# Moving the boundary between the mixer steps run before and after the expert phase (STEPS_A) and the sync-engine waits that follow it

A Trainium2 kernel in raw Bass, reviewed for correctness before it was run.

## The reference

~~~python
import numpy as np
import jax
import jax.numpy as jnp
def _softmax(x, axis=-1):
    return jax.nn.softmax(x, axis=axis)
def _gelu(x):
    return jax.nn.gelu(x, approximate=True)
def _silu(x):
    return jax.nn.silu(x)
def _sigmoid(x):
    return jax.nn.sigmoid(x)
def _layernorm(x, axis=-1, eps=1e-05):
    m = jnp.mean(x, axis=axis, keepdims=True)
    v = jnp.var(x, axis=axis, keepdims=True)
    return (x - m) / jnp.sqrt(v + eps)
def _scatter_add(tgt, idx, src, axis=0):
    return tgt.at[idx].add(src)
def _segment_sum(src, seg, n):
    return jax.ops.segment_sum(src, seg, n)
kernel_name = 'mk_prb_d1_jaxref_r8_c88366'
def setup_inputs(seed: int=0):
    np.random.seed(seed)
    _w = jnp.asarray
    def _L0_attn_setup():
        import jax, jax.numpy as jnp
        import numpy as np
        import math
        H = 128
        S = 16
        K = 4
        INNER = 2 * H
        BATCH, L = (2, 512)
        def _linrec_combine(c1, c2):
            a1, b1 = c1
            a2, b2 = c2
            return (a1 * a2, a2 * b1 + b2)
        key = jax.random.key(seed)
        ks = jax.random.split(key, 8)
        x = jax.random.normal(ks[0], (BATCH, L, H), dtype=jnp.float32)
        W_in = jax.random.normal(ks[1], (2 * INNER, H), dtype=jnp.float32) * 0.02
        conv_w = jax.random.normal(ks[2], (INNER, 1, K), dtype=jnp.float32) * 0.1
        conv_b = jnp.zeros((INNER,), dtype=jnp.float32)
        W_x = jax.random.normal(ks[3], (2 * S + INNER, INNER), dtype=jnp.float32) * 0.02
        W_dt = jax.random.normal(ks[4], (INNER, INNER), dtype=jnp.float32) * 0.02
        u = jax.random.uniform(ks[5], (INNER,), dtype=jnp.float32)
        b_dt = jnp.exp(u * (math.log(0.1) - math.log(0.001)) + math.log(0.001))
        A_log = jnp.log(jnp.broadcast_to(jnp.arange(1, S + 1, dtype=jnp.float32), (INNER, S)))
        D = jnp.ones((INNER,), dtype=jnp.float32)
        W_out = jax.random.normal(ks[6], (H, INNER), dtype=jnp.float32) * 0.02
        return {'x': x, 'W_in': W_in, 'conv_w': conv_w, 'conv_b': conv_b, 'W_x': W_x, 'W_dt': W_dt, 'b_dt': b_dt, 'A_log': A_log, 'D': D, 'W_out': W_out}
    _L0_attn_in = _L0_attn_setup()
    def _L0_ffn_setup():
        import jax, jax.numpy as jnp
        import numpy as np
        B, S, D = (4, 256, 128)
        E, H, TOP_K = (8, 256, 2)
        key = jax.random.key(seed)
        k_x, k_g, k_w1, k_w2, k_w3 = jax.random.split(key, 5)
        s_d = 1.0 / np.sqrt(D)
        s_h = 1.0 / np.sqrt(H)
        return {'x': jax.random.normal(k_x, (B, S, D), dtype=jnp.float32), 'w_gate': jax.random.normal(k_g, (D, E), dtype=jnp.float32) * s_d, 'w1': jax.random.normal(k_w1, (E, D, H), dtype=jnp.float32) * s_d, 'w3': jax.random.normal(k_w3, (E, D, H), dtype=jnp.float32) * s_d, 'w2': jax.random.normal(k_w2, (E, H, D), dtype=jnp.float32) * s_h}
    _L0_ffn_in = _L0_ffn_setup()
    _d = {'L0_attn_x': _L0_attn_in['x'], 'L0_attn_W_in': _L0_attn_in['W_in'], 'L0_attn_conv_w': _L0_attn_in['conv_w'], 'L0_attn_conv_b': _L0_attn_in['conv_b'], 'L0_attn_W_x': _L0_attn_in['W_x'], 'L0_attn_W_dt': _L0_attn_in['W_dt'], 'L0_attn_b_dt': _L0_attn_in['b_dt'], 'L0_attn_A_log': _L0_attn_in['A_log'], 'L0_attn_D': _L0_attn_in['D'], 'L0_attn_W_out': _L0_attn_in['W_out'], 'L0_ffn_w_gate': _L0_ffn_in['w_gate'], 'L0_ffn_w1': _L0_ffn_in['w1'], 'L0_ffn_w3': _L0_ffn_in['w3'], 'L0_ffn_w2': _L0_ffn_in['w2']}
    _x0 = _d['L0_attn_x']
    _d['L0_attn_x'] = jax.random.normal(jax.random.fold_in(jax.random.key(seed), 1), (32, 256, 128), dtype=_x0.dtype)
    del _x0
    return _d
def reference(L0_attn_x, L0_attn_W_in, L0_attn_conv_w, L0_attn_conv_b, L0_attn_W_x, L0_attn_W_dt, L0_attn_b_dt, L0_attn_A_log, L0_attn_D, L0_attn_W_out, L0_ffn_w_gate, L0_ffn_w1, L0_ffn_w3, L0_ffn_w2):
    def _L0_attn_ref(x, W_in, conv_w, conv_b, W_x, W_dt, b_dt, A_log, D, W_out):
        import jax, jax.numpy as jnp
        import numpy as np
        import math
        H = 128
        S = 16
        K = 4
        INNER = 2 * H
        BATCH, L = (2, 512)
        def _linrec_combine(c1, c2):
            a1, b1 = c1
            a2, b2 = c2
            return (a1 * a2, a2 * b1 + b2)
        xz = jnp.einsum('blh,ih->bli', x, W_in)
        x_proj, z = jnp.split(xz, 2, axis=-1)
        xc = jnp.transpose(x_proj, (0, 2, 1))
        xc = jax.lax.conv_general_dilated(xc, conv_w, window_strides=(1,), padding=[(K - 1, 0)], dimension_numbers=('NCH', 'OIH', 'NCH'), feature_group_count=INNER)
        xc = xc + conv_b[None, :, None]
        x_conv = jax.nn.silu(jnp.transpose(xc, (0, 2, 1)))
        x_ssm = jnp.einsum('bli,oi->blo', x_conv, W_x)
        Bm = x_ssm[..., :S]
        Cm = x_ssm[..., S:2 * S]
        dt_in = x_ssm[..., 2 * S:]
        dt = jax.nn.softplus(jnp.einsum('bli,oi->blo', dt_in, W_dt) + b_dt)
        alpha = jax.nn.sigmoid(dt * 0.1)
        B_gate = jax.nn.sigmoid(jnp.mean(Bm, axis=-1, keepdims=True))
        gated = (1.0 - alpha) * B_gate * x_conv
        alpha_c = jnp.clip(alpha, 0.01, 0.99)
        _, h = jax.lax.associative_scan(_linrec_combine, (alpha_c, gated), axis=1)
        C_gate = jax.nn.sigmoid(jnp.mean(Cm, axis=-1, keepdims=True))
        y = h * C_gate + D * x_conv
        y = y * jax.nn.silu(z)
        out = jnp.einsum('bli,hi->blh', y, W_out)
        return out
    def _L0_ffn_ref(x, w_gate, w1, w3, w2):
        import jax, jax.numpy as jnp
        import numpy as np
        B, S, D = (4, 256, 128)
        E, H, TOP_K = (8, 256, 2)
        bsz, seq_len, embed_dim = x.shape
        xt = x.reshape(-1, embed_dim)
        T = xt.shape[0]
        logits = xt @ w_gate
        top_logits, sel = jax.lax.top_k(logits, TOP_K)
        probs = jax.nn.softmax(top_logits, axis=-1).astype(x.dtype)
        h = jax.nn.silu(jnp.einsum('td,edh->eth', xt, w1)) * jnp.einsum('td,edh->eth', xt, w3)
        y = jnp.einsum('eth,ehd->etd', h, w2)
        t_idx = jnp.arange(T)
        yk = y[sel.T, t_idx[None, :], :]
        out = jnp.einsum('ktd,tk->td', yk, probs)
        return out.reshape(bsz, seq_len, embed_dim)
    x = L0_attn_x
    xn = _layernorm(x, axis=-1)
    x = x + _L0_attn_ref(xn, L0_attn_W_in, L0_attn_conv_w, L0_attn_conv_b, L0_attn_W_x, L0_attn_W_dt, L0_attn_b_dt, L0_attn_A_log, L0_attn_D, L0_attn_W_out) + _L0_ffn_ref(xn, L0_ffn_w_gate, L0_ffn_w1, L0_ffn_w3, L0_ffn_w2)
    return x
_drawn_inputs = setup_inputs
def setup_inputs(seed=0):
    import zlib
    import numpy as np
    out = dict(_drawn_inputs(seed))
    spreads = {'L0_attn_conv_b': (0.0, 0.8), 'L0_attn_D': (1.0, 0.6)}
    factors = {'L0_attn_W_in': 8.0,
     'L0_attn_conv_w': 8.0,
     'L0_attn_W_x': 8.0,
     'L0_attn_W_dt': 8.0,
     'L0_attn_b_dt': 8.0,
     'L0_attn_W_out': 8.0}
    for name, (base, spread) in spreads.items():
        noise = np.random.default_rng([zlib.crc32(name.encode()), seed]).standard_normal(out[name].shape)
        drawn = base * np.exp(spread * noise) if base else spread * noise
        out[name] = jnp.asarray(drawn.astype(out[name].dtype))
    for name, factor in factors.items():
        out[name] = (out[name] * factor).astype(out[name].dtype)
    return out
~~~

## The kernel before

This version passed the check below.

Parts that the change does not touch are left out, as marked.

~~~python
import concourse.bass as bass
from concourse import mybir
from contextlib import ExitStack
F32 = mybir.dt.float32
F32R = mybir.dt.float32r
I32 = mybir.dt.int32
U32 = mybir.dt.uint32
ALU = mybir.AluOpType
ACT = mybir.ActivationFunctionType
AX_X = mybir.AxisListType.X
P = 128
BATCH, SEQ, D = 32, 256, 128
TOKENS = BATCH * SEQ
TILES = TOKENS // P
GROUP = 512
GROUPS = TOKENS // GROUP
GT = GROUP // P
SPG = GROUP // SEQ
INNER, STATE, TAPS = 256, 16, 4
HALVES = INNER // P
EXPERTS, HID, TOP_K = 8, 256, 2
SLOTS = 512
PAIRS = TOKENS * TOP_K
SUB = SLOTS // 2
FULL = PAIRS // SLOTS - 1
MIXED = EXPERTS // 2
MOE_TILES = FULL + MIXED + 1
HALF = MOE_TILES - 1
ENTRIES = FULL + 2 * MIXED + 1
BINS = 2 * EXPERTS
STEPS_T = TOKENS // SUB
NONE = 1000.0
EPS = 1e-5
QUARTERS = 4
FILLED = 16 * 2 * GT
QT = TILES // QUARTERS
OWN, SHARE, HOME = D, D + 2, D + 4
ROW = D + 5
STEPS_A = 12
EXP_CAP = 40.0
SLOT3 = 3
REGION = TOKENS + SLOTS
CHUNKS = ((0, 1), (1, 1), (2, 2))
ROWS_V = (1, 10, 12, 13, 15)
ROWS_A = tuple(g for g in range(GROUPS) if g not in ROWS_V)
BLOCK = 2 * GT
BLOCKS = TILES // BLOCK
STORED = (STEPS_A - 2) // 2
SUMS = ((6, 7, 0, 1), (2, 3, 4, 5))
EARLY = (6, 7)
STORES = (5, 6)
OUTS = 8
CHAIN = 7
def block_kernel(nc, x, W_in, conv_w, conv_b, W_x, W_dt, b_dt, A_log, D_skip, W_out,
                 w_gate, w1, w3, w2, out):
    xs_dram = nc.dram_tensor("moe_in", (EXPERTS * REGION, ROW), F32, kind="Internal").ap()
    yt_dram = nc.dram_tensor("moe_out", (PAIRS, D), F32, kind="Internal").ap()
    ctx = ExitStack()
    with ctx:
        def sb(name, shape, dt=F32):
            return ctx.enter_context(nc.sbuf_tensor(name, shape, dt))
        def pb(name):
            return ctx.enter_context(nc.psum_tensor(name, [P, 2 * GROUP], F32))
        def sem(name):
            return ctx.enter_context(nc.semaphore(name))
        xacc = sb("xacc", [P, TILES, D])
        xnT = sb("xnT", [P, TOKENS])
        xn = sb("xn", [P, TILES * ROW])
        xn_row = xn[:, :].rearrange("p (t r) -> p t r", r=ROW)
        WinT = sb("WinT", [P, 2 * INNER])
        Wc = sb("Wc", [P, HALVES, INNER])
        WgB = sb("WgB", [P, 4, P])
        WoT = sb("WoT", [P, HALVES, D])
        cw = sb("cw", [P, HALVES, TAPS])
        cb = sb("cb", [P, HALVES])
        bdt = sb("bdt", [P, HALVES])
        dsk = sb("dsk", [P, HALVES])
        dsk8 = sb("dsk8", [P, HALVES])
        wg = sb("wg", [P, EXPERTS])
        ident = sb("ident", [P, P])
        slot_u = sb("slot_u", [P, TOP_K, TILES], U32)
        eid_i = sb("eid_i", [P, ENTRIES], I32)
        src_i = sb("src_i", [P, ENTRIES], I32)
        dst_u = sb("dst_u", [P, MOE_TILES, GT], U32)
        pad_i = sb("pad_i", [P, EXPERTS], I32)
        nbdt = sb("nbdt", [P, HALVES])
        bdt05 = sb("bdt05", [P, HALVES])
        sf = sb("sf", [P, TOP_K, TILES])
        zrow = sb("zrow", [P, 1, ROW])
        tile_r = sb("tile_r", [P, ENTRIES])
        mine = sb("mine", [P, GT, TOP_K])
        part = sb("part", [P, GT, TOP_K])
        slot_p = sb("slot_p", [P, 2, GT])
        acc = sb("acc", [P, HALVES, GROUP])
        xc = sb("xc", [P, SLOT3, HALVES, GROUP])
        sz = sb("sz", [P, SLOT3, HALVES, GROUP])
        ebuf = sb("ebuf", [P, HALVES, GROUP])
        th = sb("th", [P, HALVES, GROUP])
        al = sb("al", [P, HALVES, GROUP])
        gbuf = sb("gbuf", [P, HALVES, GROUP])
        hbuf = sb("hbuf", [P, HALVES, GROUP])
        Wtap = sb("Wtap", [P, TAPS, P])
        y2 = sb("y2", [P, HALVES, GROUP])
        thg = sb("thg", [P, SLOT3, 2, GROUP])
        whi = sb("whi", [P, 2, 2 * HID], F32R)
        wlo = sb("wlo", [P, 2, 2 * HID], F32R)
        whix = sb("whix", [P, 2 * HID], F32R)
        wlox = sb("wlox", [P, 2 * HID], F32R)
        xhi = sb("xhi", [P, 2, SLOTS], F32R)
        xlo = sb("xlo", [P, 2, SLOTS], F32R)
        def in_xn(at, n):
            return xn[:, at:at + n]
        spent = OUTS * GROUP
        w13 = [xnT[:, spent + 512 * b:spent + 512 * (b + 1)] for b in range(2)]
        w2b = [xnT[:, spent + 1024 + 256 * b:spent + 1024 + 256 * (b + 1)] for b in range(2)]
        xs = [in_xn(1536 + GT * ROW * b, GT * ROW).rearrange("p (j r) -> p j r", j=GT) for b in range(2)]
        sil = in_xn(2600, 1024)
        w13x = [in_xn(5672 + 512 * m, 512) for m in range(MIXED)]
        w2x = [in_xn(7720 + 256 * m, 256) for m in range(MIXED - 1)] + [in_xn(0, 256)]
        hid = [in_xn(3624 + 1024 * b, 1024) for b in range(2)]
        yo = [xnT[:, GROUP * b:GROUP * (b + 1)].rearrange("p (j d) -> p j d", j=GT) for b in range(OUTS)]
        def flat(t):
            return t.rearrange("p a b -> p (a b)")
        win_raw = flat(acc[:, :, :])[:, 0:512].rearrange("p (a b) -> p a b", a=4)
        wdt_raw = flat(acc[:, :, :])[:, 512:1024].rearrange("p (a b) -> p a b", a=2)
        wx_raw = flat(ebuf[:, :, :])[:, 0:512].rearrange("p (a b) -> p a b", a=2)
        wxB = ebuf[0:STATE, 1, 0:256]
        wxC = ebuf[0:STATE, 1, 256:512]
        tap_raw = sz[:, 0, 0, :].rearrange("p (k d) -> p k d", k=TAPS)
        wo_raw = flat(th[:, :, :])[:, 0:256]
        wdtT = flat(th[:, :, :])[:, 512:1024].rearrange("p (a b) -> p a b", a=2)
        inv16 = th[0:STATE, 0, 256:256 + P]
        ones_pp = flat(al[:, :, :])[:, 0:128]
        tri = flat(al[:, :, :])[:, 128:256]
        iot = flat(al[:, :, :])[:, 256:640].bitcast(I32)
        ones64 = flat(al[:, :, :])[:, 640:704]
        thr = flat(al[:, :, :])[:, 704:704 + STEPS_T]
        skip = flat(al[:, :, :])[:, 736:736 + BINS]
        size = flat(al[:, :, :])[:, 752:752 + BINS]
        cum = flat(al[:, :, :])[:, 768:768 + BINS]
        first = flat(al[:, :, :])[:, 784:785 + BINS]
        pairs = flat(al[:, :, :])[:, 804:804 + EXPERTS]
        cap = flat(al[:, :, :])[:, 816:817]
        rev = flat(al[:, :, :])[:, 832:840]
        tix = flat(al[:, :, :])[:, 840:840 + ENTRIES]
        nte = flat(al[:, :, :])[:, 896:904]
        reg0 = flat(al[:, :, :])[:, 912:920]
        eid_f = flat(al[:, :, :])[:, 920:920 + ENTRIES]
        row_f = flat(al[:, :, :])[:, 960:960 + ENTRIES]
        pad_f = flat(al[:, :, :])[:, 1008:1016]
        st = flat(gbuf[:, :, :])[:, 0:QT * 6].rearrange("p (j s) -> p j s", s=6)
        mv = flat(gbuf[:, :, :])[:, 128:256].rearrange("p (q j s) -> p q j s", q=QUARTERS, s=2)
        var = flat(gbuf[:, :, :])[:, 256:320].rearrange("p (q j) -> p q j", q=QUARTERS)
        rst = flat(gbuf[:, :, :])[:, 320:384].rearrange("p (q j) -> p q j", q=QUARTERS)
        lnv = flat(gbuf[:, :, :])[:, 384:448].rearrange("p (q j) -> p q j", q=QUARTERS)
        nrt = flat(gbuf[:, :, :])[:, 448:448 + QT]
        rstd = sb("rstd", [P, QUARTERS, QT])
        shift = sb("shift", [P, QUARTERS, QT])
        def je(t):
            return t.rearrange("p (j e) -> p j e", e=EXPERTS)
        L = je(hbuf[:, 0, :])
        L2 = je(hbuf[:, 1, :])
        oh1, oh2 = je(thg[:, 2, 0, :]), je(thg[:, 2, 1, :])
        msk = je(y2[:, 0, :])
        tmp = je(y2[:, 1, :])
        tot = je(sz[:, 2, 0, :])
        inc = je(sz[:, 2, 1, :])
        m1 = gbuf[:, 1, 0:64]
        m2 = gbuf[:, 1, 64:128]
        c1 = gbuf[:, 1, 128:192]
        dlt = gbuf[:, 1, 320:384]
        den = gbuf[:, 1, 384:448]
        cmp_m = flat(xc[:, 2, :, :])[:, 0:EXPERTS * STEPS_T].rearrange("p (e m) -> p e m", e=EXPERTS)
        cmp_t = flat(xc[:, 2, :, :])[:, 256:256 + ENTRIES * BINS].rearrange("p (t e) -> p t e", e=BINS)
        cmp_s = flat(y2[:, :, :])[:, 0:ENTRIES * BINS].rearrange("p (t e) -> p t e", e=BINS)
        tail = flat(xc[:, 2, :, :])[:, 896:896 + ENTRIES]
        at_t = flat(xc[:, 2, :, :])[:, 936:936 + ENTRIES]
        odd = flat(xc[:, 2, :, :])[:, 976:976 + ENTRIES]
        PA, PB, PC, PD = pb("PA"), pb("PB"), pb("PC"), pb("PD")
# ... lines 180 to 208 left out
        s_xr = sem("s_xr")
        s_xp = sem("s_xp")
        s_z = sem("s_z")
        s_tap0 = sem("s_tap0")
        s_taps = sem("s_taps")
# ... lines 214 to 228 left out
        s_add = sem("s_add")
        s_w13 = [sem(f"s_w13_{b}") for b in range(2)]
        s_w2 = [sem(f"s_w2_{b}") for b in range(2)]
        s_xs = [sem(f"s_xs_{b}") for b in range(2)]
        s_ys = [sem(f"s_ys_{b}") for b in range(OUTS)]
        s_w13x = [sem(f"s_w13x_{m}") for m in range(MIXED)]
        s_w2x = [sem(f"s_w2x_{m}") for m in range(MIXED)]
        s_whi = sem("s_whi")
        s_wlo = sem("s_wlo")
        s_whix = sem("s_whix")
        s_wlox = sem("s_wlox")
        s_T = sem("s_T")
        s_xhi = sem("s_xhi")
        s_xlo = sem("s_xlo")
        s_h1 = sem("s_h1")
        s_h3 = sem("s_h3")
        s_sil = sem("s_sil")
        s_hid = sem("s_hid")
        s_y = sem("s_y")
        s_yc = sem("s_yc")
        s_mine = sem("s_mine")
        s_part = sem("s_part")
        s_ps = sem("s_ps")
        s_dst = sem("s_dst")
        s_got = [sem(f"s_got_{k}") for k in range(BLOCKS)]
        s_base = sem("s_base")
        s_store = sem("s_store")
        x_q = x.rearrange("b l d -> (b l) d").rearrange("(q j p) d -> q p j d", q=QUARTERS, p=P)
        out_t = out.rearrange("b l d -> (b l) d").rearrange("(j p) d -> p j d", p=P)
        yt_b = yt_dram.rearrange("(b k p j) d -> p b k j d", k=TOP_K, p=P, j=BLOCK)
        out_b = out.rearrange("b l d -> (b l) d").rearrange("(b p j) d -> p b j d", p=P, j=BLOCK)
        ctx.enter_context(nc.allow_non_contiguous_dma(reason="three vectors of 256 elements"))
        block = ctx.enter_context(nc.Block())
        def mixer(eng, step, first, last):
            def whole(g):
                step(g, g % SLOT3, g + 1 < GROUPS, 0 <= g < GROUPS, 1 <= g <= GROUPS, g >= 2)
            start = max(first, 2)
            for g in range(first, min(start, last)):
                whole(g)
            turns = max(min(last, GROUPS - 1) - start, 0) // SLOT3
            if turns:
                with eng.Fori(0, turns) as i:
                    for k in range(SLOT3):
                        step(i * SLOT3 + (start + k), (start + k) % SLOT3, True, True, True, True)
            for g in range(start + turns * SLOT3, last):
                whole(g)
        def logits_at(q):
            return (q + 1) % 2 * 512 + q // 2 * 256
        def rows_v(quarters):
            return sum(g < quarters * QT // GT for g in ROWS_V)
        def rows_a(quarters):
            return sum(g < quarters * QT // GT for g in ROWS_A)
        def rows_at(t, n):
            if isinstance(t, int):
                return sum(32 if FULL <= u < HALF else 16 for u in range(t % 2, t + 1, 2))
            return n * 16 + 16
        def slots(t):
            return SUB if isinstance(t, int) and t == HALF else SLOTS
        def halves(ap, t):
            n = slots(t)
            return ap if n == SLOTS else ap.rearrange("p (c s) -> p c s", c=HALVES)[:, :, 0:n]
        def is_mixed(t):
            return isinstance(t, int) and FULL <= t < HALF
        @block.sync
        def _(sp):
            for q in range(QUARTERS):
                if q == 0:
                    sp.dma_start(xacc[:, 0:QT // 2, :], x_q[q][:, 0:QT // 2]).then_inc(s_x0, 16)
                    sp.dma_start(xacc[:, QT // 2:QT, :], x_q[q][:, QT // 2:QT]).then_inc(s_x[q], 16)
                else:
                    sp.dma_start(xacc[:, q * QT:(q + 1) * QT, :], x_q[q]).then_inc(s_x[q], 16)
                if q == 0:
                    sp.dma_start(wg[:, :], w_gate).then_inc(s_wg, 16)
            sp.dma_start(win_raw, W_in.rearrange("(a p) h -> p a h", p=P)).then_inc(s_wld, 16)
            sp.dma_start(wdt_raw, W_dt.rearrange("(a p) k -> p a k", p=P)).then_inc(s_wld, 16)
            sp.dma_start(wx_raw, W_x[2 * STATE:, :].rearrange("(a p) i -> p a i", p=P)).then_inc(s_wld, 16)
            sp.dma_start(wxB, W_x[0:STATE, :]).then_inc(s_wld, 16)
            sp.dma_start(wxC, W_x[STATE:2 * STATE, :]).then_inc(s_wld, 16)
            sp.dma_start(wo_raw, W_out).then_inc(s_wld, 16)
            sp.dma_start(cw[:, :, :], conv_w.rearrange("(c p) o k -> p c (o k)", p=P)).then_inc(s_wld, 16)
            sp.dma_start(cb[:, :], conv_b.rearrange("(c p) -> p c", p=P)).then_inc(s_wld, 16)
            sp.dma_start(bdt[:, :], b_dt.rearrange("(c p) -> p c", p=P)).then_inc(s_wld, 16)
            sp.dma_start(dsk[:, :], D_skip.rearrange("(c p) -> p c", p=P)).then_inc(s_wld, 16)
            def entry(table, t, last):
                at = slice(t, t + 1) if isinstance(t, int) else bass.ds(t, 1)
                return sp.value_load(table[0:1, at], min_val=0, max_val=last)
            def load_up(t, b):
                e = entry(eid_i, t, EXPERTS - 1)
                row = entry(src_i, t, EXPERTS * REGION - SLOTS)
                sp.wait_ge(s_whi, t - 1)
                sp.wait_ge(s_wlo, t - 1)
                dst = w13[b].rearrange("p (a h) -> p a h", a=2)
                sp.dma_start(dst[:, 0, :], w1[bass.ds(e, 1)].rearrange("e d h -> d (e h)")).then_inc(s_w13[b], 16)
                sp.dma_start(dst[:, 1, :], w3[bass.ds(e, 1)].rearrange("e d h -> d (e h)")).then_inc(s_w13[b], 16)
                sp.wait_ge(s_T, t - 1)
                sp.wait_ge(s_part, t - 1)
                sp.wait_ge(s_dst, t - 1)
                sp.dma_start(xs[b],
                             xs_dram[bass.ds(row, SLOTS), :].rearrange("(j p) d -> p j d", p=P)).then_inc(s_xs[b], 16)
            def load_up_last(t, b):
                at = FULL + 2 * (t - FULL) if t >= FULL else t
                e = entry(eid_i, at, EXPERTS - 1)
                sp.wait_ge(s_whi, t - 1)
                sp.wait_ge(s_wlo, t - 1)
                dst = w13[b].rearrange("p (a h) -> p a h", a=2)
                sp.dma_start(dst[:, 0, :], w1[bass.ds(e, 1)].rearrange("e d h -> d (e h)")).then_inc(s_w13[b], 16)
                sp.dma_start(dst[:, 1, :], w3[bass.ds(e, 1)].rearrange("e d h -> d (e h)")).then_inc(s_w13[b], 16)
                parts = 2 if is_mixed(t) else 1
                n = slots(t) // parts
                for h in range(parts):
                    row = entry(src_i, at + h, EXPERTS * REGION - SLOTS)
                    if h == 0:
                        sp.wait_ge(s_T, t - 1)
                        sp.wait_ge(s_part, t - 1)
                        sp.wait_ge(s_dst, t - 1)
                    sp.dma_start(xs[b][:, h * (n // P):(h + 1) * (n // P), :],
                                 xs_dram[bass.ds(row, n), :].rearrange("(j p) d -> p j d", p=P)).then_inc(s_xs[b], 16)
                return e
            def load_down_last(t, b, e):
                sp.wait_ge(s_y, t - 1)
                sp.dma_start(w2b[b].rearrange("p (o k d) -> p o k d", o=1, k=HALVES),
                             w2[bass.ds(e, 1)].rearrange("e (k p) d -> p e k d", p=P)).then_inc(s_w2[b], 16)
            def load_down(t, b):
                e = entry(eid_i, t, EXPERTS - 1)
                sp.wait_ge(s_y, t - 1)
                sp.dma_start(w2b[b].rearrange("p (o k d) -> p o k d", o=1, k=HALVES),
                             w2[bass.ds(e, 1)].rearrange("e (k p) d -> p e k d", p=P)).then_inc(s_w2[b], 16)
            sp.wait_ge(s_eid, 1)
            sp.wait_ge(s_zrow, 1)
            for e in range(EXPERTS):
                row = entry(pad_i, e, EXPERTS * REGION - SLOTS)
                sp.dma_start(xs_dram[bass.ds(row, SLOTS), :].rearrange("(j p) d -> p j d", p=P),
                             zrow[:, :, :].broadcast_to([P, GT, ROW])).then_inc(s_fill, 16)
            sp.wait_ge(s_fill, 16 * EXPERTS)
            def store_base(k):
                sp.wait_ge(s_add, 2 * k + 3)
                at = slice(k * BLOCK, (k + 1) * BLOCK)
                sp.dma_start(out_t[:, at], xacc[:, at]).then_inc(s_base, 16)
            for k in range(STORED - 1):
                store_base(k)
            sp.wait_ge(s_xp, 12)
            sp.wait_ge(s_z, 12)
            first = []
            for t in range(2):
                e = entry(eid_i, t, EXPERTS - 1)
                first.append(entry(src_i, t, EXPERTS * REGION - SLOTS))
                dst = w13[t].rearrange("p (a h) -> p a h", a=2)
                sp.dma_start(dst[:, 0, :], w1[bass.ds(e, 1)].rearrange("e d h -> d (e h)")).then_inc(s_w13[t], 16)
                sp.dma_start(dst[:, 1, :], w3[bass.ds(e, 1)].rearrange("e d h -> d (e h)")).then_inc(s_w13[t], 16)
                sp.dma_start(w2b[t].rearrange("p (o k d) -> p o k d", o=1, k=HALVES),
                             w2[bass.ds(e, 1)].rearrange("e (k p) d -> p e k d", p=P)).then_inc(s_w2[t], 16)
            sp.wait_ge(s_scat, 16 * TOP_K * TILES)
            for t in range(2):
                sp.dma_start(xs[t], xs_dram[bass.ds(first[t], SLOTS), :].rearrange("(j p) d -> p j d", p=P)).then_inc(s_xs[t], 16)
            load_up(2, 0)
            load_up(3, 1)
            store_base(STORED - 1)
            with sp.Fori(0, (FULL - 4) // 2) as i:
                load_down(i * 2 + 2, 0)
                load_up(i * 2 + 4, 0)
                load_down(i * 2 + 3, 1)
                load_up(i * 2 + 5, 1)
            t = 2 + (FULL - 4) // 2 * 2
            load_down(t, t % 2)
            held = {t + 2: load_up_last(t + 2, t % 2)}
            load_down(t + 1, (t + 1) % 2)
            for t in range(t + 2, MOE_TILES):
                if t + 1 < MOE_TILES:
                    held[t + 1] = load_up_last(t + 1, (t + 1) % 2)
                load_down_last(t, t % 2, held[t])
            for k in STORES:
                sp.wait_ge(s_got[k], 16 * TOP_K)
                sp.wait_ge(s_add, 2 * k + 3)
                at = slice(k * BLOCK, (k + 1) * BLOCK)
                sp.dma_start(out_t[:, at], xacc[:, at]).then_inc(s_store, 16)
            last = ((TILES - BLOCK, GT), (TILES - GT, 2), (TILES - 2, 2))
            sp.wait_ge(s_got[BLOCKS - 1], 16 * TOP_K)
            for n, (j, jn) in enumerate(last):
                sp.wait_ge(s_add, GROUPS + n)
                sp.dma_start(out_t[:, j:j + jn], xacc[:, j:j + jn]).then_inc(s_store, 16)
            sp.wait_ge(s_store, 16 * (len(STORES) + len(last)))
        @block.gpsimd
        def _(gp):
            gp.memset(ident[:, :], 0.0).then_inc(s_cst, 1)
            gp.memset(tri, 0.0).then_inc(s_cst, 1)
            gp.memset(ones_pp, 1.0).then_inc(s_cst, 1)
            gp.memset(inv16, 1.0 / STATE).then_inc(s_cst, 1)
            gp.memset(ones64, 1.0).then_inc(s_cst, 1)
            gp.iota(iot[:, 0:STEPS_T], [[SUB, STEPS_T]], base=0, channel_multiplier=0).then_inc(s_cst, 1)
            gp.iota(iot[:, 128:128 + EXPERTS], [[-1, EXPERTS]], base=EXPERTS, channel_multiplier=0).then_inc(s_cst, 1)
            gp.iota(iot[:, 256:256 + FULL], [[2, FULL]], base=0, channel_multiplier=0).then_inc(s_cst, 1)
            gp.iota(iot[:, 256 + FULL:256 + ENTRIES], [[1, 2 * MIXED + 1]], base=0, channel_multiplier=0).then_inc(s_cst, 1)
            gp.iota(iot[:, 320:320 + EXPERTS], [[REGION, EXPERTS]], base=0, channel_multiplier=0).then_inc(s_cst, 1)
            gp.iota(iot[:, 136:136 + STORED * BLOCK], [[TOP_K * P * BLOCK, STORED], [P, BLOCK]], base=0,
                    channel_multiplier=1).then_inc(s_cst, 1)
            gp.iota(iot[:, 136 + STORED * BLOCK:136 + TILES], [[TOP_K * P * BLOCK, BLOCKS - STORED], [1, BLOCK]],
                    base=STORED * TOP_K * P * BLOCK, channel_multiplier=BLOCK).then_inc(s_cst, 1)
            gp.iota(iot[:, 200:201], [[0, 1]], base=PAIRS, channel_multiplier=1).then_inc(s_cst, 1)
            gp.wait_ge(s_cst, 13)
            gp.affine_select(out=ident[:, :], in_=ident[:, :], compare_op=ALU.not_equal, fill=1.0,
                             base=0, pattern=[[-1, P]], channel_multiplier=1).then_inc(s_cst, 1)
            gp.affine_select(out=tri, in_=tri, compare_op=ALU.is_ge, fill=1.0,
                             base=0, pattern=[[-1, P]], channel_multiplier=1).then_inc(s_cst, 1)
            gp.wait_ge(s_wld, 16 * 10)
            for k in range(TAPS):
                gp.tensor_scalar(tap_raw[:, k, :], win_raw[:, 0, :], cw[:, 0, k:k + 1], None, ALU.mult).then_inc(s_tapw, 1)
            for n, (q0, qn) in enumerate(CHUNKS):
                gp.wait_ge(s_slot, n + 1)
                gp.wait_ge(s_xn, rows_v(q0 + qn))
                if rows_a(q0 + qn):
                    gp.wait_ge(s_xna, rows_a(q0 + qn))
                for j in range(q0 * QT, (q0 + qn) * QT):
                    for k in range(TOP_K):
                        gp.indirect_dma_start(xs_dram, bass.IndirectOffsetOnAxis(ap=slot_u[:, k, j:j + 1], axis=0),
                                              xn_row[:, j, :], None).then_inc(s_scat, 16)
            for t in range(MOE_TILES):
                gp.wait_ge(s_dst, t + 1)
                gp.wait_ge(s_yc, t + 1)
                for j in range(slots(t) // P):
                    gp.indirect_dma_start(yt_dram, bass.IndirectOffsetOnAxis(ap=dst_u[:, t, j:j + 1], axis=0),
                                          yo[t % OUTS][:, j, :], None, bounds_check=PAIRS - 1, oob_is_err=False).then_inc(s_ys[t % OUTS], 16)
            for b in range(OUTS):
                gp.wait_ge(s_ys[b], 16 * sum(slots(t) // P for t in range(b, MOE_TILES, OUTS)))
            gp.wait_ge(s_base, 16 * STORED)
            for some in SUMS:
                for c in range(TOP_K):
                    for k in some:
                        if c:
                            gp.wait_ge(s_got[k], 16)
                        elif k >= STORED and k not in EARLY:
                            gp.wait_ge(s_add, 2 * k + 3)
                        dst = out_b[:, k] if k < STORED else xacc[:, k * BLOCK:(k + 1) * BLOCK, :]
                        gp.dma_start(dst, yt_b[:, k, c], accum_op=ALU.add,
                                     max_dma_last_dim=BLOCK * D * 4).then_inc(s_got[k], 16)
            for k in range(STORED):
                gp.wait_ge(s_got[k], 16 * TOP_K)
        @block.tensor
        def _(pe):
            def setup(r):
                if r == 0:
                    pe.wait_ge(s_wld, 16 * 10)
                    for a in range(4):
                        pe.transpose(PB[:, a * P:(a + 1) * P], win_raw[:, a, :], ident[:, :])
                    for kb in range(2):
                        for ob in range(2):
                            at = 512 + kb * 256 + ob * 128
                            last = pe.transpose(PB[:, at:at + P], wdt_raw[:, ob, kb * P:(kb + 1) * P], ident[:, :])
                elif r == 1:
                    pe.wait_ge(s_wcp, 2)
                    for ib in range(2):
                        pe.transpose(PB[:, ib * P:(ib + 1) * P], wo_raw[:, ib * P:(ib + 1) * P], ident[:, :])
                    for n, rows in enumerate((wxB, wxC)):
                        for ib in range(2):
                            at = 512 + (n * 2 + ib) * P
                            last = pe.matmul(PB[:, at:at + P], rows[:, ib * P:(ib + 1) * P], inv16, start=True, stop=True)
                else:
                    pe.wait_ge(s_wcp, 4)
                    for ib in range(2):
                        for kb in range(2):
                            last = pe.matmul(PB[:, ib * 256:(ib + 1) * 256], wx_raw[:, kb, ib * P:(ib + 1) * P],
                                             wdtT[:, kb, :], start=(kb == 0), stop=(kb == 1))
                    pe.wait_ge(s_tapw, TAPS)
                    for k in range(TAPS):
                        last = pe.transpose(PB[:, 512 + k * P:512 + (k + 1) * P], tap_raw[:, k, :], ident[:, :])
                last.then_inc(s_wtp, 1)
            pe.wait_ge(s_cst, 15)
            pe.wait_ge(s_wg, 16)
            def logits(g):
                pe.wait_ge(s_xnT, g + 1)
                q = g * GT // QT
                if q >= 2:
                    pe.wait_ge(s_lcp, q - 1)
                for j in range(GT * g, GT * g + GT):
                    at = logits_at(q) + (j - q * QT) * EXPERTS
                    last = pe.matmul(PC[:, at:at + P], xnT[:, j * P:(j + 1) * P],
                                     wg[:, :].unsqueeze(1).broadcast_to([P, P // EXPERTS, EXPERTS]),
                                     start=True, stop=True)
                last.then_inc(s_lg, 1)
            def ranks(n):
                q0, qn = CHUNKS[n]
                pe.wait_ge(s_msk, n + 1)
                m = msk[:, q0 * QT:(q0 + qn) * QT, :].rearrange("p j e -> p (j e)")
# ... lines 511 to 551 left out
            def convolved(g):
                pe.matmul(PA[:, GROUP:2 * GROUP], WinT[:, P:2 * P], source(g), start=True, stop=True).then_inc(s_xr, 1)
                pe.matmul(PA[:, SEQ:GROUP], WinT[:, 0:P], source(g, SEQ, SEQ), start=True, stop=True)
                for j in range(TAPS):
                    last = pe.matmul(PA[:, j:SEQ], Wtap[:, TAPS - 1 - j, :], source(g, 0, SEQ - j),
                                     start=(j == 0), stop=(j == TAPS - 1))
                last.then_inc(s_xp, 1)
            def mix(g, slot, a, b, c, d):
                static = isinstance(g, int)
                if a and not (static and g == STEPS_A):
                    if not (static and g + 1 < 1):
                        pe.wait_ge(s_taps, g + 1)
# ... lines 564 to 568 left out
                if a:
# ... lines 570 to 573 left out
                    for c_ in range(HALVES):
                        last = pe.matmul(PB[:, c_ * GROUP:(c_ + 1) * GROUP],
                                         WinT[:, INNER + c_ * P:INNER + (c_ + 1) * P], source(g), start=True, stop=True)
                    last.then_inc(s_z, 1)
                if b:
                    if static and g == STEPS_A:
                        pe.wait_ge(s_yc, MOE_TILES)
                    gates(g, slot, b)
# ... lines 582 to 618 left out
            pe.sem_inc(s_out, 1)
            mixer(pe, mix, 0, STEPS_A)
            def transp(t, n, b, first):
                pe.wait_ge(s_xs[b], rows_at(t, n))
# ... lines 623 to 628 left out
            def up(t, b, first):
                pe.wait_ge(s_wlo, t + 1)
                pe.wait_ge(s_xhi, t + 1)
                for m, (ps, free, done) in enumerate(((PA, s_sil, s_h1), (PB, s_hid, s_h3))):
                    if not first:
                        pe.wait_ge(free, t)
                    elif m == 0:
                        pe.wait_ge(s_taps, STEPS_A + 1)
                    else:
                        pe.wait_ge(s_sz, STEPS_A + 1)
                        pe.wait_ge(s_add, STEPS_A - 1)
                    out_c = [ps[:, c_ * SLOTS:(c_ + 1) * SLOTS] for c_ in range(HALVES)]
                    w_c = [slice(m * HID + c_ * P, m * HID + (c_ + 1) * P) for c_ in range(HALVES)]
# ... lines 642 to 667 left out
            def down(t, n, b, first):
# ... lines 669 to 681 left out
                last.then_inc(s_y, 1)
            pe.wait_ge(s_thg, STEPS_A)
            transp(0, 0, 0, True)
            up(0, 0, True)
# ... lines 686 to 704 left out
            pe.wait_ge(s_sil, MOE_TILES)
            convolved(STEPS_A)
            t = MOE_TILES - 1
            down(t, t // 2, t % 2, False)
            pe.wait_ge(s_hid, MOE_TILES)
            mixer(pe, mix, STEPS_A, GROUPS - 1)
            g = GROUPS - 1
            project(g, g % SLOT3, True)
# ... lines 713 to 725 left out
        def _(act):
# ... lines 727 to 745 left out
            def softmax_exp(n):
                q0, qn = CHUNKS[n]
                J = slice(q0 * QT, (q0 + qn) * QT)
# ... lines 749 to 803 left out
            def mix(g, slot, a, b, c, d, held=False):
# ... lines 805 to 808 left out
                def conv():
# ... lines 810 to 812 left out
                    act.activation(acc[:, 1, :], PA[:, GROUP:2 * GROUP], ACT.Identity,
                                   bias=cb[:, 1:2], scale=cw[:, 1, TAPS - 1:TAPS])
                    act.wait_ge(s_xp, g + 2)
                    if not (static and g < 2):
                        act.wait_ge(s_ch, g * CHAIN - CHAIN)
# ... lines 818 to 820 left out
                def decay():
# ... lines 822 to 831 left out
                    act.activation(al[:, :, :], th[:, :, :], ACT.Copy, bias=0.5, scale=0.5).then_inc(s_al, 1)
                if c and static and g == STEPS_A:
                    decay()
                if a:
                    conv()
                if c and not (static and g == STEPS_A):
                    decay()
                if b:
# ... lines 840 to 852 left out
                if a and not held:
                    act.wait_ge(s_z, g + 2)
                    act.activation(sz[:, nxt].rearrange("p a b -> p (a b)"), PB[:, :], ACT.Silu).then_inc(s_sz, 1)
                if b:
# ... lines 857 to 866 left out
            act.wait_ge(s_tab, 1)
            mixer(act, mix, 1, STEPS_A - 1)
            def round_w(t, n, b, first):
                act.wait_ge(s_w13[b], n * 32 + 32)
# ... lines 871 to 898 left out
            def tile_step(t, n, b, more):
# ... lines 900 to 904 left out
                if more:
                    round_x(t + 1, 1 - b)
            held = STEPS_A - 1
            mix(held, held % SLOT3, True, True, True, True, True)
            round_w(0, 0, 0, True)
            round_x(0, 0)
            act.wait_ge(s_z, held + 2)
            act.activation(sz[:, STEPS_A % SLOT3].rearrange("p a b -> p (a b)"), PB[:, :], ACT.Silu).then_inc(s_sz, 1)
            round_w(1, 0, 1, True)
            act.wait_ge(s_taps, held + 2)
            act.activation(xc[:, STEPS_A % SLOT3].rearrange("p a b -> p (a b)")[:, SEQ:2 * GROUP], flat(acc[:, :, :])[:, SEQ:2 * GROUP],
                           ACT.Silu).then_inc(s_xc, 1)
            gate(0, True)
# ... lines 918 to 933 left out
            for t in range(opening + 2 * turns, MOE_TILES):
                tile_step(t, t // 2, t % 2, t + 1 < MOE_TILES)
            mixer(act, mix, STEPS_A, GROUPS + 2)
        @block.vector
        def _(ve):
# ... lines 939 to 1115 left out
            H = QT // 2
# ... lines 1117 to 1196 left out
            ve.wait_ge(s_eid, 1)
            mixer(ve, mix, 1, STEPS_A - 1)
            mixer(ve, mix_before_experts, STEPS_A - 1, STEPS_A)
            def low(t, b, first):
                ve.wait_ge(s_xhi, t + 1)
# ... lines 1202 to 1222 left out
            def match(t, n, b, first):
# ... lines 1224 to 1227 left out
                if is_mixed(t):
                    at = FULL + 2 * (t - FULL)
                    for h in range(2):
                        J = slice(h * (GT // 2), (h + 1) * (GT // 2))
# ... lines 1232 to 1284 left out
            low_w(0, 0, True)
            held = STEPS_A - 1
            low(0, 0, True)
            chain(held, held % SLOT3, 1)
# ... lines 1289 to 1302 left out
            for t in range(opening + turns * OUTS, MOE_TILES):
                static_step_v(t)
            g = STEPS_A
            slot = g % SLOT3
            chain(g, slot, 0)
# ... lines 1308 to 1320 left out
            softplus(g)
            for g in range(STEPS_A + 1, GROUPS - 2):
                mix(g, g % SLOT3, True, True, True, True)
            g = GROUPS - 2
# ... lines 1325 to 1359 left out
_INS = ['L0_attn_x', 'L0_attn_W_in', 'L0_attn_conv_w', 'L0_attn_conv_b', 'L0_attn_W_x', 'L0_attn_W_dt',
        'L0_attn_b_dt', 'L0_attn_A_log', 'L0_attn_D', 'L0_attn_W_out', 'L0_ffn_w_gate', 'L0_ffn_w1',
        'L0_ffn_w3', 'L0_ffn_w2']
_OUTS = [((BATCH, SEQ, D), 'float32')]
def kernel(**inputs):
# ... lines 1365 to 1370 left out
    for name in _INS:
        a = _np.ascontiguousarray(inputs[name])
        arrays[f"in_{name}_dram"] = a
        args.append(nc.dram_tensor(f"in_{name}_dram", a.shape, _mybir.dt.from_np(a.dtype), kind="ExternalInput").ap())
    for i, (shape, dtype) in enumerate(_OUTS):
        dt = _mybir.dt.from_np(_np.dtype(dtype))
        args.append(nc.dram_tensor(f"out_{i}_dram", shape, dt, kind="ExternalOutput").ap())
# ... lines 1378 to 1381 left out
~~~

## The change

The kernel runs some of the sixteen mixer groups before the expert phase and the rest after it. This version moves one group from before to after by setting `STEPS_A` to 11, so that expert work starts earlier. The sync engine's waits on `s_xp` and `s_z`, which guard the first expert weight loads into spent columns of `xnT`, are written in terms of `STEPS_A` instead of the literal 12. Loop bounds, buffer slots and the split of stored blocks are meant to follow from the constant.

~~~diff
--- before.py
+++ after.py
@@ -35,9 +35,9 @@
 FILLED = 16 * 2 * GT
 QT = TILES // QUARTERS
 OWN, SHARE, HOME = D, D + 2, D + 4
 ROW = D + 5
-STEPS_A = 12
+STEPS_A = 11
 EXP_CAP = 40.0
 SLOT3 = 3
 REGION = TOKENS + SLOTS
 CHUNKS = ((0, 1), (1, 1), (2, 2))
@@ -365,10 +365,10 @@
                 at = slice(k * BLOCK, (k + 1) * BLOCK)
                 sp.dma_start(out_t[:, at], xacc[:, at]).then_inc(s_base, 16)
             for k in range(STORED - 1):
                 store_base(k)
-            sp.wait_ge(s_xp, 12)
-            sp.wait_ge(s_z, 12)
+            sp.wait_ge(s_xp, STEPS_A)
+            sp.wait_ge(s_z, STEPS_A)
             first = []
             for t in range(2):
                 e = entry(eid_i, t, EXPERTS - 1)
                 first.append(entry(src_i, t, EXPERTS * REGION - SLOTS))
~~~

## The check

The check is the build for the chip, then a run in the instruction-level simulator with its race detector on. The run must end, and the outputs must be finite and agree with the reference within bounds. The ways it can end:

A. it passes
B. a data race: two accesses to the same memory (SBUF, PSUM or DRAM) that nothing orders, a PSUM bank conflict among them
C. a semaphore race: a wait that different increments can meet, or an increment or clear that is not ordered with a wait and can change what the wait sees
D. deadlock or hang: instructions wait on each other for ever, whether the build finds the cycle, the simulator stops, or the run times out
E. NaN or inf turns up in an output or on the way
F. wrong values: finite, but they differ from the reference by more than the check allows
G. a read of memory that was never written or still holds another tile's data, or an access out of bounds
H. the build refuses the kernel: no space, an operand or instruction that the hardware rules do not allow, or a check of the builder such as low-precision accumulation
I. the chip stops the program with an error

## The review, before the run

**Weight loads into `xnT`.** `spent = OUTS * GROUP` is 4096. `w13` therefore covers columns 4096–5119 and `w2b` covers 5120–5631, which are exactly groups 8, 9 and 10.

ScalarE waits `s_xp >= g + 2` in step g, and step g prepares group g+1. A count of 11 therefore means groups 0–10 are convolved, and `s_z >= 11` says the same for z. Both counts reach 12 before the experts start, so the waits are reachable and just sufficient. Group 11 begins at column 5632 and is not overwritten. Safe.

**Mixer trips.**
- TensorE `mixer(pe, mix, 0, 11)` runs 0 and 1 statically, then three turns covering 2–10.
- ScalarE and VectorE `mixer(..., 1, 10)` run 1, two turns covering 2–7, then 8 and 9 statically. Step 10 is handled by the held code.
- After the experts, TensorE's mixer starts at 11, makes one turn covering 11–13, then runs 14. ScalarE runs the same turn and then 14–17.
- Step `STEPS_A` is the first step of a one-turn loop in both versions, so the `static and g == STEPS_A` cases behave alike.
- TensorE's step 10 is now inside the loop, where its step 11 used to be static. Only a hidden special case for `STEPS_A - 1` could be hurt by that.
- Slots use `% SLOT3` throughout the visible code.

**Counts of `s_add`.** The final waits show that group g is complete at g+2, except group 15, which is added in two halves. The experts wait for `STEPS_A - 1` = 10, which covers groups 0–8. `store_base(3)` needs 9, so it is reachable. No deadlock is visible.

**Block bookkeeping.** This is the place that deserves the least trust. `STORED = (STEPS_A - 2) // 2` was 5 and is now 4. The writers of `out` were:
- base stores plus DRAM accumulation for blocks 0–4;
- `STORES = (5, 6)` from `xacc`;
- the `last` list for block 7.

That covered all eight blocks. Now the base stores run only for `range(STORED)`, blocks 0–3. `STORES` is still the literal `(5, 6)`, and `last` starts at `TILES - BLOCK`, which is block 7. Nothing visible stores block 4.

GpSimd takes `dst = out_b[:, k] if k < STORED else xacc[...]`. For k = 4 the expert results therefore go into `xacc[:, 32:40, :]`. They are added correctly there, after `s_add >= 11` and with the second accumulate after `s_got[4] >= 16`. No later DMA copies that slice to `out`.

Tokens 4096–5119, an eighth of the output, are never written. The sync engine's last wait is `16 * (len(STORES) + len(last))`. It counts only the stores that exist, so the run ends normally without noticing the gap. The final increment of `s_got[4]` is also waited on by no `wait_ge`, which fits a block with no consumer.

Moving the block out of the base set was right in itself: group 9 is added only after the experts, so block 4 is not complete early. The missing part is adding 4 to `STORES`.

**Row layout in `yt_dram`.** Both iotas are written in terms of `STORED`. Block 4 now gets the `p * BLOCK + j` order, which matches its `xacc` destination. Safe.

**Races.** Accumulation into `out_b` for blocks 0–3 waits `s_base >= 16 * STORED`. Accumulation into `xacc` blocks 4 and 5 waits `s_add >= 2 * k + 3`. The `EARLY` blocks 6 and 7 keep their old order. No new unordered pair is visible.

**Build.** No tensor shape or allocation changes, and the iota counts still total 64 columns.

**How it shows.** The simulator fills unwritten memory with NaN, so the 1024 missing rows should come back as NaN and fail the finite check. If the output buffer started as zeros, the same fault would appear as wrong values.

A: 3%, B: 4%, C: 1%, D: 4%, E: 68%, F: 13%, G: 5%, H: 1%, I: 1%

Forecast: E

## The result

The version produced NaN or inf.

~~~text
output 0 (32, 256, 128): relative error nan (under 2e-2 is asked for); farthest at (16, 0, 0): nan for -2.1234982013702393; 131072 of 1048576 elements are not finite
~~~

## The repair

A later version passed the same check. Against the failing version:

~~~diff
--- before.py
+++ after.py
@@ -42,19 +42,19 @@
 REGION = TOKENS + SLOTS
 CHUNKS = ((0, 1), (1, 1), (2, 2))
 ROWS_V = (1, 10, 12, 13, 15)
 ROWS_A = tuple(g for g in range(GROUPS) if g not in ROWS_V)
 BLOCK = 2 * GT
 BLOCKS = TILES // BLOCK
 STORED = (STEPS_A - 2) // 2
 SUMS = ((6, 7, 0, 1), (2, 3, 4, 5))
 EARLY = (6, 7)
-STORES = (5, 6)
+STORES = (4, 5, 6)
 OUTS = 8
 CHAIN = 7
 def block_kernel(nc, x, W_in, conv_w, conv_b, W_x, W_dt, b_dt, A_log, D_skip, W_out,
                  w_gate, w1, w3, w2, out):
     xs_dram = nc.dram_tensor("moe_in", (EXPERTS * REGION, ROW), F32, kind="Internal").ap()
     yt_dram = nc.dram_tensor("moe_out", (PAIRS, D), F32, kind="Internal").ap()
     ctx = ExitStack()
     with ctx:
         def sb(name, shape, dt=F32):
~~~

## Why

**The fault.** Each block of eight tiles has to reach `out` by one of three routes, and the change moved one route while leaving the other two in place. `STORED = (STEPS_A - 2) // 2` follows the constant. It was (12 − 2) // 2 = 5 and becomes (11 − 2) // 2 = 4.

The routes to `out` in the failing version are:

- `store_base(k)` copies `xacc` to `out` for k in 0..3, as `range(STORED - 1)` plus the later `store_base(STORED - 1)`. GpSimd then accumulates the expert results into `out_b[:, k]` for those blocks.
- `for k in STORES:` copies `xacc` to `out`, and `STORES` is still the literal `(5, 6)`.
- The `last` list covers tiles 56 to 63, which is block 7.

Blocks 0–3, 5, 6 and 7 are stored. Block 4 is not. With `dst = out_b[:, k] if k < STORED else xacc[...]`, GpSimd now adds block 4's expert results into tiles 32–39 of `xacc`, and no later DMA moves those tiles to `out`.

**The arithmetic of the message.** `BLOCK = 2 * GT` is 8 tiles, or 1024 tokens. Block 4 is tokens 4096 to 5119. Token 4096 divided by `SEQ` = 256 is batch row 16, position 0, so the first missing element is (16, 0, 0), the place the tool names. The block has 1024 × 128 = 131072 elements, exactly the number reported as not finite. The simulator fills unwritten memory with NaN, so rows that nothing stores read back as NaN.

The run still ended. The final wait is `16 * (len(STORES) + len(last))` = 16 × 5 = 80, and that counts only stores that exist. The second completion of `s_got[4]`, which takes it to 32, is awaited by no instruction in the printed code of this version.

**The repair.** One line changes: `STORES = (4, 5, 6)`. The store loop then waits `s_got[4] >= 32` and `s_add >= 2 * 4 + 3 = 11`, and copies tiles 32–39 of `xacc` to `out`. The first wait means both accumulations have landed. The second means that groups 8 and 9, which make up block 4, have been added by the mixer. The final wait rises by itself to 16 × 6 = 96.

This cures the fault. The block's values were already being formed in `xacc`, and the repair supplies the missing copy. The rest of the repair diff is context.

**What has nothing to do with it.** The repaired version still has `STEPS_A = 11`, and the repair diff does not touch the sync engine's `s_xp` and `s_z` waits. That version passes, so the change of the constant and those two waits were not wrong under this check. The iotas that build the destination rows also split on `STORED`. They give 4 × 8 + 4 × 8 = 64 columns, and block 4's new row order matches its new destination in `xacc`.

**Not settled.** Deriving the list as `tuple(range(STORED, BLOCKS - 1))` would give (5, 6) at 12 steps and (4, 5, 6) at 11. That form is not run. Other values of `STEPS_A` are also not run.

## On a chip

Yes: the code issues no store to those 1024 rows of `out`, so on a chip they would keep whatever the output buffer held before, and no wait in the printed code would hold the kernel back for them. This rests on the code; no chip run is shown, and the NaN itself comes from the simulator's fill of unwritten memory.

## The review in hindsight

The review was right in both cause and letter. The deciding step was to list every writer of `out` block by block before and after the change, and to see that `STORED` moved from 5 to 4 while "`STORES` is still the literal `(5, 6)`".

It then followed block 4 to its new destination in `xacc` and found no DMA leaving it. It gave tokens 4096–5119, an eighth of the output; the tool reported 131072 of 1048576 elements and named (16, 0, 0), which is token 4096.

It also explained why the run would not hang: the final wait counts only the stores that exist. It separated the correct half of the move, accumulating block 4 in `xacc`, from the missing half, and its suggested repair was the one that passed. The items it closed as safe, among them the two rewritten waits and the `yt_dram` row order, stayed as they were in the passing version. No real flaw shows.

## What to carry to other kernels

When a constant moves a boundary between two ways of producing the output, list for each block of the output which store writes it, and check that the lists together cover every block exactly once. Look for literal tuples beside constants that are derived: here `STORED` followed `STEPS_A` and `STORES` did not. A final wait computed from the length of the store list cannot reveal a block that the list leaves out, because it shrinks and grows with that list.
